# A change to a kernel

A Trainium2 kernel in Tile. Each change is traced through the code before it is run; then its result is given, and at the end why.

## The reference

~~~python
import numpy as np
import jax
import jax.numpy as jnp
def _softmax(x, axis=-1):
    return jax.nn.softmax(x, axis=axis)
def _gelu(x):
    return jax.nn.gelu(x, approximate=True)
def _silu(x):
    return jax.nn.silu(x)
def _sigmoid(x):
    return jax.nn.sigmoid(x)
def _layernorm(x, axis=-1, eps=1e-05):
    m = jnp.mean(x, axis=axis, keepdims=True)
    v = jnp.var(x, axis=axis, keepdims=True)
    return (x - m) / jnp.sqrt(v + eps)
def _scatter_add(tgt, idx, src, axis=0):
    return tgt.at[idx].add(src)
def _segment_sum(src, seg, n):
    return jax.ops.segment_sum(src, seg, n)
kernel_name = 'mk_macaron_d1_jaxref_r4_72aa84'
def setup_inputs(seed: int=0):
    np.random.seed(seed)
    _w = jnp.asarray
    def _L0_attn_setup():
        import jax, jax.numpy as jnp
        import numpy as np
        B, S, D = (2, 512, 512)
        N_HEADS, N_KV_HEADS = (16, 4)
        HEAD_DIM = D // N_HEADS
        def _apply_rope(xh, positions):
            Dh = xh.shape[-1]
            half = Dh // 2
            freqs = 1.0 / 10000.0 ** (jnp.arange(half, dtype=jnp.float32) / half)
            angles = positions[:, None].astype(jnp.float32) * freqs[None, :]
            cos, sin = (jnp.cos(angles), jnp.sin(angles))
            xp = xh.reshape(*xh.shape[:-1], half, 2)
            x0, x1 = (xp[..., 0], xp[..., 1])
            r0 = x0 * cos - x1 * sin
            r1 = x0 * sin + x1 * cos
            return jnp.stack([r0, r1], axis=-1).reshape(xh.shape)
        key = jax.random.key(seed)
        ks = jax.random.split(key, 5)
        x = jax.random.normal(ks[0], (B, S, D), dtype=jnp.float32)
        W_q = jax.random.normal(ks[1], (D, D), dtype=jnp.float32) * 0.02
        W_k = jax.random.normal(ks[2], (D, N_KV_HEADS * HEAD_DIM), dtype=jnp.float32) * 0.02
        W_v = jax.random.normal(ks[3], (D, N_KV_HEADS * HEAD_DIM), dtype=jnp.float32) * 0.02
        W_o = jax.random.normal(ks[4], (D, D), dtype=jnp.float32) * 0.02
        return {'x': x, 'W_q': W_q, 'W_k': W_k, 'W_v': W_v, 'W_o': W_o}
    _L0_attn_in = _L0_attn_setup()
    def _L0_ffn_setup():
        import jax, jax.numpy as jnp
        import numpy as np
        def _sparsify_2to4(h):
            B, S, I = h.shape
            g = h.reshape(B, S, I // 4, 4)
            a = jnp.abs(g)
            _, idx = jax.lax.top_k(a, 2)
            pos = jnp.arange(4)
            mask = (pos == idx[..., 0:1]) | (pos == idx[..., 1:2])
            return (g * mask.astype(g.dtype)).reshape(B, S, I)
        key = jax.random.key(seed)
        k1, k2, k3, k4 = jax.random.split(key, 4)
        B, S, H, I = (4, 512, 512, 2048)
        x = jax.random.normal(k1, (B, S, H), dtype=jnp.float32)
        w_gate = jax.random.normal(k2, (H, I), dtype=jnp.float32) / np.sqrt(H)
        w_up = jax.random.normal(k3, (H, I), dtype=jnp.float32) / np.sqrt(H)
        w_down = jax.random.normal(k4, (I, H), dtype=jnp.float32) / np.sqrt(I)
        return {'x': x, 'w_gate': w_gate, 'w_up': w_up, 'w_down': w_down}
    _L0_ffn_in = _L0_ffn_setup()
    _d = {'L0_attn_x': _L0_attn_in['x'], 'L0_attn_W_q': _L0_attn_in['W_q'], 'L0_attn_W_k': _L0_attn_in['W_k'], 'L0_attn_W_v': _L0_attn_in['W_v'], 'L0_attn_W_o': _L0_attn_in['W_o'], 'L0_ffn_w_gate': _L0_ffn_in['w_gate'], 'L0_ffn_w_up': _L0_ffn_in['w_up'], 'L0_ffn_w_down': _L0_ffn_in['w_down']}
    _x0 = _d['L0_attn_x']
    _d['L0_attn_x'] = jax.random.normal(jax.random.fold_in(jax.random.key(seed), 1), (8, 512, 512), dtype=_x0.dtype)
    del _x0
    return _d
def reference(L0_attn_x, L0_attn_W_q, L0_attn_W_k, L0_attn_W_v, L0_attn_W_o, L0_ffn_w_gate, L0_ffn_w_up, L0_ffn_w_down):
    def _L0_attn_ref(x, W_q, W_k, W_v, W_o):
        import jax, jax.numpy as jnp
        import numpy as np
        B, S, D = (2, 512, 512)
        N_HEADS, N_KV_HEADS = (16, 4)
        HEAD_DIM = D // N_HEADS
        def _apply_rope(xh, positions):
            Dh = xh.shape[-1]
            half = Dh // 2
            freqs = 1.0 / 10000.0 ** (jnp.arange(half, dtype=jnp.float32) / half)
            angles = positions[:, None].astype(jnp.float32) * freqs[None, :]
            cos, sin = (jnp.cos(angles), jnp.sin(angles))
            xp = xh.reshape(*xh.shape[:-1], half, 2)
            x0, x1 = (xp[..., 0], xp[..., 1])
            r0 = x0 * cos - x1 * sin
            r1 = x0 * sin + x1 * cos
            return jnp.stack([r0, r1], axis=-1).reshape(xh.shape)
        b, s, d = x.shape
        positions = jnp.arange(s)
        rep = N_HEADS // N_KV_HEADS
        Q = (x @ W_q).reshape(b, s, N_HEADS, HEAD_DIM).transpose(0, 2, 1, 3)
        K = (x @ W_k).reshape(b, s, N_KV_HEADS, HEAD_DIM).transpose(0, 2, 1, 3)
        V = (x @ W_v).reshape(b, s, N_KV_HEADS, HEAD_DIM).transpose(0, 2, 1, 3)
        Qr = _apply_rope(Q, positions)
        K_rep = jnp.tile(K, (1, rep, 1, 1))
        V_rep = jnp.tile(V, (1, rep, 1, 1))
        Kr = _apply_rope(K_rep, positions)
        scores = jnp.einsum('bhqd,bhkd->bhqk', Qr, Kr) / HEAD_DIM ** 0.5
        weights = jax.nn.softmax(scores, axis=-1)
        out = jnp.einsum('bhqk,bhkd->bhqd', weights, V_rep)
        out = out.transpose(0, 2, 1, 3).reshape(b, s, d)
        return out @ W_o
    def _L0_ffn_ref(x, w_gate, w_up, w_down):
        import jax, jax.numpy as jnp
        import numpy as np
        def _sparsify_2to4(h):
            B, S, I = h.shape
            g = h.reshape(B, S, I // 4, 4)
            a = jnp.abs(g)
            _, idx = jax.lax.top_k(a, 2)
            pos = jnp.arange(4)
            mask = (pos == idx[..., 0:1]) | (pos == idx[..., 1:2])
            return (g * mask.astype(g.dtype)).reshape(B, S, I)
        h = jax.nn.silu(jnp.einsum('bsh,hi->bsi', x, w_gate)) * jnp.einsum('bsh,hi->bsi', x, w_up)
        h_sparse = _sparsify_2to4(h)
        return jnp.einsum('bsi,ih->bsh', h_sparse, w_down)
    x = L0_attn_x
    x = x + 0.5 * _L0_ffn_ref(_layernorm(x, axis=-1), L0_ffn_w_gate, L0_ffn_w_up, L0_ffn_w_down)
    x = x + _L0_attn_ref(_layernorm(x, axis=-1), L0_attn_W_q, L0_attn_W_k, L0_attn_W_v, L0_attn_W_o)
    x = x + 0.5 * _L0_ffn_ref(_layernorm(x, axis=-1), L0_ffn_w_gate, L0_ffn_w_up, L0_ffn_w_down)
    return x
_drawn_inputs = setup_inputs
def setup_inputs(seed=0):
    import zlib
    import numpy as np
    out = dict(_drawn_inputs(seed))
    spreads = {}
    factors = {'L0_attn_W_q': 8.0, 'L0_attn_W_k': 8.0, 'L0_attn_W_v': 5.002, 'L0_attn_W_o': 5.093}
    for name, (base, spread) in spreads.items():
        noise = np.random.default_rng([zlib.crc32(name.encode()), seed]).standard_normal(out[name].shape)
        drawn = base * np.exp(spread * noise) if base else spread * noise
        out[name] = jnp.asarray(drawn.astype(out[name].dtype))
    for name, factor in factors.items():
        out[name] = (out[name] * factor).astype(out[name].dtype)
    return out
~~~

## The kernel

This version passes the check below. Parts that the changes do not touch are left out, as marked.

~~~python
import math
from collections import deque
from contextlib import ExitStack
from functools import partial
import concourse.bass as bass
import concourse.tile as tile
from concourse import mybir
from concourse._compat import with_exitstack
from concourse.masks import make_identity
FP = mybir.dt.float32
BF = mybir.dt.bfloat16
AF = mybir.ActivationFunctionType
ALU = mybir.AluOpType
AX = mybir.AxisListType
PSUM = bass.MemoryType.PSUM
P = 128
N_HEADS, N_KV, HD = 16, 4, 32
EPS = 1e-5
SWAP = [i ^ 1 for i in range(32)]
QUARTERS = 16
@with_exitstack
def macaron_block(
# ... lines 23 to 33 left out
):
    nc = tc.nc
    B, S, D = x.shape
    ND = D // P
    NT = S // P
    NCH = w_gu.shape[0]
    KV = N_KV * HD
    HALF = S // 2
    const = ctx.enter_context(tc.tile_pool(name="const", bufs=1))
    dram = ctx.enter_context(tc.tile_pool(name="dram", bufs=1, space=bass.MemoryType.DRAM))
    xp = ctx.enter_context(tc.tile_pool(name="xp", bufs=1))
    xtp = ctx.enter_context(tc.tile_pool(name="xtp", bufs=2))
    hp = ctx.enter_context(tc.tile_pool(name="hp", bufs=3))
    ep = ctx.enter_context(tc.tile_pool(name="ep", bufs=2))
    tp = ctx.enter_context(tc.tile_pool(name="tp", bufs=2))
    wgp = ctx.enter_context(tc.tile_pool(name="wgp", bufs=QUARTERS))
    cp = ctx.enter_context(tc.tile_pool(name="cp", bufs=2))
    wdp = ctx.enter_context(tc.tile_pool(name="wdp", bufs=3))
    sp = ctx.enter_context(tc.tile_pool(name="sp", bufs=1))
    wap = ctx.enter_context(tc.tile_pool(name="wap", bufs=1))
    qkvp = ctx.enter_context(tc.tile_pool(name="qkvp", bufs=1))
    pp = ctx.enter_context(tc.tile_pool(name="pp", bufs=2))
    xnp = ctx.enter_context(tc.tile_pool(name="xnp", bufs=4))
    work = ctx.enter_context(tc.tile_pool(name="work", bufs=2))
    small = ctx.enter_context(tc.tile_pool(name="small", bufs=3))
    ps_mm = ctx.enter_context(tc.tile_pool(name="ps_mm", bufs=1, space=PSUM))
    ps_sc = ctx.enter_context(tc.tile_pool(name="ps_sc", bufs=1, space=PSUM))
    ps_acc = ctx.enter_context(tc.tile_pool(name="ps_acc", bufs=1, space=PSUM))
    ctx.enter_context(tc.manual_schedule())
    tokens = []
    for b in range(B):
        between = [dram.tile([S, D], FP, name=f"x{i}_{b}") for i in (1, 2)]
        tokens.append([x[b], *between, out[b]])
    def load_x(b, i):
        xb = xp.tile([P, NT, D], FP, tag="x", name="x")
        for t in range(NT):
            nc.sync.dma_start(out=xb[:, t, :], in_=tokens[b][i][t * P : (t + 1) * P, :])
        return xb
    Q11, Q12, Q22, Q21, S1, S2, S3, S4 = range(8)
    gu_sums = [dram.tile([P, 4, 2, ND // 2, P], FP, name=f"gu_{i}") for i in range(2 * NCH)]
# ... lines 74 to 78 left out
    for block in blocks:
        for i in range(2 * NCH):
            if block == blocks[0]:
                order = Q11, Q12, Q21, Q22, S1, S2, S3, S4
            elif block == blocks[-1] and i >= 2 * NCH - 2:
                order = Q11, Q12, Q21, Q22
            else:
                order = Q11, S1, S2, S4, S3, Q12, Q22
            coming.extend((block, i, q) for q in order)
    quarters = {}
    def load_quarters(*used):
        for key in used:
            del quarters[key]
        while coming and len(quarters) < QUARTERS:
            block, i, q = key = coming.popleft()
            quarters[key] = w = wgp.tile([P, 2, ND // 2, P], FP, tag="w", name="w")
            if q <= Q21:
                nc.sync.dma_start(out=w, in_=w_gu[i // 2, i % 2][:, q])
            elif block != blocks[0]:
                nc.sync.dma_start(out=w, in_=gu_sums[i][:, q - S1])
    xs = {(0, 0): load_x(0, 0)}
    load_quarters()
    ident = const.tile([P, P], FP, name="ident")
    make_identity(nc, ident)
    minus_half = const.tile([P, 1], FP, name="minus_half")
    nc.vector.memset(minus_half, -0.5)
    ones = const.tile([P, P], BF, name="ones")
    nc.vector.memset(ones, 1.0)
    ones32 = const.tile([P, HD], FP, name="ones32")
    nc.vector.memset(ones32, 1.0)
    dummy = const.tile([P, 2], FP, name="dummy")
    nc.vector.memset(dummy, 0.0)
    z = const.tile([P, NT, N_KV, HD], BF, name="z")
    nc.vector.memset(z, 0.0)
    identb = const.tile([P, P], BF, name="identb")
    HEARD, TOLD = 0.2, 0.15
    at = {"pe": 0.0, "dve": 0.0, "act": 0.0}
    urgent, put_off, for_later = deque(), deque(), deque()
    def takes(engine, us, ready=0.0):
        at[engine] = max(at[engine], ready) + us
        return at[engine]
    def pe_heard():
        return at["pe"] + HEARD
    class Later:
        def __init__(self, us, does, ready, queue):
            self.us, self.does, self.ready, self.queue, self.end = us, does, ready, queue, None
        def run(self):
            assert self.queue.popleft() is self
            self.does()
            self.end = takes("dve", self.us, self.ready)
        def fits(self, slack):
            return max(at["dve"], self.ready) + self.us <= at["pe"] + slack
    def later(us, does, ready=None, queue=put_off):
        queue.append(Later(us, does, pe_heard() if ready is None else ready, queue))
        return queue[-1]
    def soon(us, does, ready=None):
        return later(us, does, ready, urgent)
    def ensure(entries):
        for entry in entries:
            while entry.end is None:
                entry.queue[0].run()
        return max((entry.end for entry in entries), default=0.0)
    def when(entries):
        return max((math.inf if entry.end is None else entry.end for entry in entries), default=0.0)
    class Slots:
        def __init__(self, pool, tag, bufs):
            self.pool, self.tag, self.uses = pool, tag, deque([[] for _ in range(bufs)])
        def tile(self, shape, dtype, name):
            self.ready = ensure(self.uses.popleft())
            self.uses.append([])
            return self.pool.tile(shape, dtype, tag=self.tag, name=name)
        def used(self, entry, back=0):
            self.uses[-1 - back].append(entry)
            return entry
    p_slots = Slots(pp, "p", 2)
    w_slots = Slots(work, "w", 2)
    row_slots = Slots(cp, "row", 2)
    corner_slots = Slots(cp, "corner", 2)
    wa_slots = Slots(wap, "wa", 1)
    sc_slots = Slots(ps_sc, "sc", 1)
    acc_slots = Slots(ps_acc, "acc", 1)
    banks = deque([i, [], 0.0] for i in range(3))
    class Bank:
        def __init__(self, shape, name, dtype=FP):
            self.slot = banks.popleft()
            takes("pe", 0.0, max(self.slot[2], ensure(self.slot[1])) + TOLD)
            self.slot[1:] = [], 0.0
            self.tile = ps_mm.tile(shape, dtype, tag=f"mm{self.slot[0]}", name=name)
        def free(self, entries=(), end=0.0):
            self.slot[1:] = list(entries), end
            banks.append(self.slot)
    def copied(dst, src):
        act, dve = max(at["act"], pe_heard()) + 0.6, max(at["dve"], pe_heard()) + 0.62
        if act < dve + 0.2:
            nc.scalar.copy(dst, src)
            return takes("act", 0.6, pe_heard())
        nc.vector.tensor_copy(dst, src)
        return takes("dve", 0.62, pe_heard())
    def function(f):
        nc.scalar.activation(dummy[:, 1:2], dummy[:, 0:1], f)
        takes("act", 1.4)
    def transposed(parts):
        kind = parts[0].dtype
        tr = Bank([P, 4, P], "tr", kind)
        for c, part in enumerate(parts):
            nc.tensor.transpose(tr.tile[:, c, :], part, ident if kind == FP else identb)
        takes("pe", 0.65 if kind == FP else 0.45)
        return tr
    def now():
        return 0.0
    in_xT = []
    def layernorm_t(got, tag, src=None, xb=None):
        xn = []
        for t in range(NT):
            xn.append(xnp.tile([P, D], FP, tag=tag, name="xn"))
            if xb is None:
                nc.sync.dma_start(out=xn[t], in_=src[t * P : (t + 1) * P, :])
        mv = small.tile([P, NT, 2], FP, tag="mv", name="mv")
        rs = small.tile([P, 4, NT], FP, tag="rs", name="rs")
        def moments(t):
            st = small.tile([P, 6], FP, tag="st", name="st")
            nc.vector.bn_stats(out=st, in_=xn[t] if xb is None else xb[:, t, :])
            nc.vector.bn_aggr(out=mv[:, t, :], in_=st)
        def scales(ts):
            at = slice(ts[0], ts[-1] + 1)
            va, r0, q, nb = (rs[:, i, at] for i in range(4))
            nc.gpsimd.tensor_scalar(va, mv[:, at, 1], EPS, None, ALU.add)
            nc.gpsimd.tensor_tensor(r0, va, minus_half.to_broadcast([P, len(ts)]), ALU.pow)
            for _ in range(2):
                nc.gpsimd.tensor_tensor(q, r0, r0, ALU.mult)
                nc.gpsimd.tensor_tensor(q, q, va, ALU.mult)
                nc.gpsimd.tensor_scalar(q, q, -0.5, 1.5, ALU.mult, ALU.add)
                nc.gpsimd.tensor_tensor(r0, r0, q, ALU.mult)
            nc.gpsimd.tensor_tensor(nb, mv[:, at, 0], r0, ALU.mult)
            nc.gpsimd.tensor_scalar(nb, nb, -1.0, None, ALU.mult)
        def normalise(t):
            nc.scalar.activation(xn[t], xn[t], AF.Identity, bias=rs[:, 3, t : t + 1], scale=rs[:, 1, t : t + 1])
            takes("act", 0.82)
        def turn(t):
            if t == 0:
                assert len(in_xT) < 2
                in_xT.append(got)
                got["xT"] = xtp.tile([P, ND, S], FP, tag="xT", name="xT")
            xT = got["xT"]
            tr = transposed([xn[t][:, c * P : (c + 1) * P] for c in range(ND)])
            nc.scalar.copy(xT[:, :, t * P : (t + 1) * P], tr.tile)
            tr.free(end=takes("act", 0.6, pe_heard()))
        def sums():
            xT = got["xT"]
            (b11, b12), (b21, b22) = ([xT[:, 2 * i : 2 * i + 2, j * HALF : (j + 1) * HALF] for j in range(2)] for i in range(2))
            got["sums"] = ts = tp.tile([P, 4, 2, HALF], FP, tag="ts", name="ts")
            got["made"] = [
                later(0.62, partial(nc.vector.tensor_tensor, ts[:, i], a, b, ALU.subtract), at["act"])
                for i, a, b in ((0, b12, b11), (1, b22, ts[:, 0]), (2, b22, b12), (3, b21, ts[:, 1]))
            ]
        if xb is None:
# ... lines 235 to 246 left out
            for t in range(NT):
                normalise(t)
                end = at["act"]
                yield now if t < NT - 1 else lambda: end if len(in_xT) < 2 else None
            for t in range(NT):
                turn(t)
                yield now
            if tag == "xf":
                sums()
        else:
            function(AF.Sqrt)
            for t in range(NT + 1):
                if t < NT:
                    moments(t)
                    va = rs[:, 0, t : t + 1]
                    nc.vector.tensor_scalar(va, mv[:, t, 1:2], EPS, None, ALU.add)
                    nc.scalar.activation(va, va, AF.Sqrt)
                if t:
                    i = t - 1
                    nc.vector.reciprocal(rs[:, 1, i : i + 1], rs[:, 0, i : i + 1])
                    nc.vector.tensor_scalar(
                        xn[i], xb[:, i, :], mv[:, i, 0:1], rs[:, 1, i : i + 1], ALU.subtract, ALU.mult
                    )
                    turn(i)
            function(AF.Silu)
            sums()
    def fill(slack=HEARD):
        while True:
            steps = thin["next"]
            for queue in (urgent, put_off, for_later):
                if queue and queue[0].fits(slack):
                    queue[0].run()
                    break
            else:
                if not steps or max(at["dve"], steps[1]) + steps[0] > at["pe"] + slack:
                    return
                step()
    thin = {"steps": iter(()), "next": None, "halves": 2}
    def keep_two_of_four(h, made, sums=None, halves=(0, 1)):
        thin["halves"] = halves[0]
        def magnitudes(half):
            a = sp.tile([P, 4, HALF], FP, tag="a", name="a")
            nc.scalar.activation(a, h[:, :, half * HALF : (half + 1) * HALF], AF.Abs)
            takes("act", 1.06, at["dve"])
            return a
        yield 0.0, at["pe"] + 2.0
        ensure(made)
        a = magnitudes(halves[0])
        for half in halves:
            hh = h[:, :, half * HALF : (half + 1) * HALF]
            yield 0.7, at["act"]
            m = sp.tile([P, 8, HALF], BF, tag="m", name="m")
            g01, g23, g02, g13, g03, g12, s0, s1 = (m[:, i, :] for i in range(8))
            nc.vector.tensor_tensor(m[:, 0:2, :], a[:, 0:4:2, :], a[:, 1:4:2, :], ALU.is_ge)
            yield 0.72, 0.0
            nc.vector.tensor_tensor(m[:, 2:4, :], a[:, 0:2, :], a[:, 2:4, :], ALU.is_ge)
            yield 0.7, 0.0
            nc.vector.tensor_tensor(g03, a[:, 0, :], a[:, 3, :], ALU.is_ge)
            nc.vector.tensor_tensor(g12, a[:, 1, :], a[:, 2, :], ALU.is_ge)
            if half != halves[-1]:
                a = magnitudes(half + 1)
            yield 0.4, 0.0
            nc.vector.tensor_tensor(s0, g01, g02, ALU.add)
            nc.vector.tensor_tensor(s1, g12, g13, ALU.add)
            yield 0.4, 0.0
            nc.vector.tensor_tensor(s0, s0, g03, ALU.add)
            nc.vector.tensor_tensor(s1, s1, g01, ALU.subtract)
            yield 0.4, 0.0
            nc.vector.tensor_tensor(g02, g02, g12, ALU.add)
            nc.vector.tensor_tensor(g03, g03, g13, ALU.add)
            yield 0.4, 0.0
            nc.vector.tensor_tensor(g02, g23, g02, ALU.subtract)
            nc.vector.tensor_tensor(g03, g03, g23, ALU.add)
            for r, (s, op, n) in enumerate(
                ((s0, ALU.is_ge, 2.0), (s1, ALU.is_ge, 1.0), (g02, ALU.is_ge, 0.0), (g03, ALU.is_le, 1.0))
            ):
                yield 0.36, 0.0
                nc.vector.scalar_tensor_tensor(hh[:, r, :], s, n, hh[:, r, :], op, ALU.mult)
            if sums is not None:
                (h11, h21), (h12, h22) = ([h[:, i::2, :HALF], h[:, i::2, HALF:]] for i in range(2))
                if half == 0:
                    nc.gpsimd.tensor_tensor(sums[:, 2], h11, h12, ALU.add)
                else:
                    nc.gpsimd.tensor_tensor(sums[:, 1], h21, h22, ALU.add)
                    nc.gpsimd.tensor_tensor(sums[:, 0], h11, h22, ALU.add)
                    nc.gpsimd.tensor_tensor(h12, h12, h22, ALU.subtract)
                    nc.gpsimd.tensor_tensor(h21, h21, h11, ALU.subtract)
            thin["halves"] = half + 1
    def step():
        us, ready = thin["next"]
        thin["next"] = next(thin["steps"], None)
        takes("dve", us, ready)
    def need(halves):
        while thin["halves"] < halves and thin["next"]:
            step()
    def begin(steps):
        while thin["next"]:
            step()
        thin["steps"] = steps
        thin["next"] = next(steps)
    gu_made, written = {}, {}
    owed = []
    HD2 = D // 2
    PRODUCTS = (
# ... lines 351 to 358 left out
    SUMS = ("11+22", "12-22", "21-11", "11+12", "21+22")
    combined = {
        (g, name): dram.tile([P, 4, HD2], FP, name=f"wd_{g}_{i}")
# ... lines 362 to 364 left out
    def combine_down():
        for c in range(NCH):
            raw = p_slots.tile([P, 4, D], FP, "raw")
# ... lines 368 to 372 left out
            sums = wa_slots.tile([P, 6, 2, HD2], FP, "sums")
            def combine(i, name, c=c, quarter=quarter, sums=sums):
                op = ALU.add if name[2] == "+" else ALU.subtract
                nc.vector.tensor_tensor(sums[:, i], quarter[name[:2]], quarter[name[3:]], op)
                nc.sync.dma_start(out=combined[c // 2, name][:, c % 2 * 2 : c % 2 * 2 + 2, :], in_=sums[:, i])
# ... lines 378 to 382 left out
    def down_weights(g, name):
        w = wdp.tile([P, 4, HD2], FP, tag="wd", name="wd")
        if (g, name) in combined:
            nc.sync.dma_start(out=w, in_=combined[g, name])
        else:
            i = int(name[0]) - 1
            for q in range(2):
                nc.sync.dma_start(
                    out=w[:, 2 * q : 2 * q + 2, :], in_=w_down[2 * g + q][:, i::2, i * HD2 : (i + 1) * HD2]
                )
        return w
    def ffn(b, final, last):
# ... lines 395 to 397 left out
        def store(xb, ts):
            for t in ts:
                nc.sync.dma_start(out=done[t * P : (t + 1) * P, :], in_=xb[:, t, :])
        def products(hs, g):
            operands = []
            def load():
                if len(operands) < len(PRODUCTS):
                    operands.append(down_weights(g, PRODUCTS[len(operands)][1]))
            def product(i):
                name, _, quarters = PRODUCTS[i]
                y = Bank([P, 2, HD2], "y")
                for t in range(2):
                    for n in range(4):
                        h, e = hs[n // 2]
                        if name in ("11+22", "21+22", "11+12"):
                            part = e[:, ("11+22", "21+22", "11+12").index(name), n % 2, :]
                        else:
                            row, col = int(name[0]) - 1, int(name[1]) - 1
                            part = h[:, 2 * (n % 2) + col, row * HALF : (row + 1) * HALF]
                        nc.tensor.matmul(
                            out=y.tile[:, t, :],
                            lhsT=part[:, t * P : (t + 1) * P],
                            rhs=operands[i][:, n, :],
                            start=(n == 0),
                            stop=(n == 3),
                        )
                takes("pe", 3.69)
                load()
                xb = xs[b, final]
                def add(half, side, sign, ends):
                    to = xb[:, 2 * half : 2 * half + 2, side * HD2 : (side + 1) * HD2]
                    nc.vector.scalar_tensor_tensor(to, y.tile, 0.5 * sign, to, ALU.mult, ALU.add)
                    if ends and g == NCH // 2 - 1 and i >= 5:
                        store(xb, (0, 1) if i == 5 else (2, 3))
                fill()
                y.free([soon(0.62, partial(add, *to, to == quarters[-1])) for to in quarters])
                written[b, final] = y.slot[1]
            for _ in range(3):
                load()
            return [(1 if i < 2 else 2, partial(product, i)) for i in range(len(PRODUCTS))]
        def down(h, w, c, t):
            xb = xs[b, final]
            y = Bank([P, D], "y")
            for r in range(4):
                nc.tensor.matmul(
                    out=y.tile, lhsT=h[:, r, t * P : (t + 1) * P], rhs=w[:, r, :], start=(r == 0), stop=(r == 3)
                )
            takes("pe", 3.62)
            fill()
            nc.vector.scalar_tensor_tensor(xb[:, t, :], y.tile, 0.5, xb[:, t, :], ALU.mult, ALU.add)
            y.free(end=takes("dve", 0.62, pe_heard()))
            if c == NCH - 1:
                store(xb, (t,))
        def hidden(h, i, r, cols):
            n = cols.stop - cols.start
            for m in range(2):
                ps = Bank([P, n], "gu")
                for k in range(ND):
                    w = quarters[(b, final), i, ((Q11, Q12), (Q21, Q22))[r % 2][k // 2]]
                    nc.tensor.matmul(
                        out=ps.tile, lhsT=w[:, m, k % 2, :], rhs=xT[:, k, cols], start=(k == 0), stop=(k == ND - 1)
                    )
                takes("pe", 3.62 * n / S)
                fill()
                if m == 0:
                    nc.scalar.activation(h[:, r, cols], ps.tile, AF.Silu)
                    ps.free(end=takes("act", 0.6, pe_heard()))
                else:
                    nc.vector.tensor_tensor(h[:, r, cols], h[:, r, cols], ps.tile, ALU.mult)
                    ps.free(end=takes("dve", 0.62, max(pe_heard(), at["act"])))
                yield n / S
        def woven(h, i, r, last_one):
            ts = normed[b, final]["sums"]
            b11, b21, b22 = xT[:, 0:2, :HALF], xT[:, 2:4, :HALF], xT[:, 2:4, HALF:]
            def product(bank, q, rhs, first, ready=0.0):
                lhs = quarters[(b, final), i, q]
                takes("pe", 0.0, ready + TOLD)
                for m in range(2):
                    for k in range(2):
                        nc.tensor.matmul(
                            out=bank.tile[:, m, :],
                            lhsT=lhs[:, m, k, :],
                            rhs=rhs[:, k, :],
                            start=(first and m == 0 and k == 0),
                            stop=(k == 1),
                            skip_group_check=True,
                        )
                takes("pe", 1.83)
                if not opens:
                    load_quarters(((b, final), i, q))
                fill()
            def add(to, bank, ready):
                nc.vector.tensor_tensor(to, bank.tile, to, ALU.add)
                return takes("dve", 0.62, max(pe_heard(), ready))
            row = row_slots.tile([P, 2, S], FP, "row")
            corner = corner_slots.tile([P, 2, HALF], FP, "corner")
            left, right = row[:, :, :HALF], row[:, :, HALF:]
            x = Bank([P, 2, HALF], "x")
            product(x, Q11, b11, True)
            end = copied(left, x.tile)
            yield 0.5
            takes("pe", 0.0, ensure(normed[b, final].pop("made", ())) + TOLD)
            v = Bank([P, 2, HALF], "v")
            product(v, S1, ts[:, 0], True, ensure(gu_made.pop(i, ())))
            at_corner = copied(corner, v.tile)
            yield 0.5
            product(x, S2, ts[:, 1], False, end)
            end = at_right = copied(right, x.tile)
            yield 0.5
            product(v, S4, b22, False, at_corner)
            v.free(end=add(right, v, at_right))
            yield 0.5
            product(x, S3, ts[:, 2], False, end)
            end = add(corner, x, at_corner)
            nc.scalar.activation(h[:, r + 1, HALF:], corner[:, 0, :], AF.Silu)
            takes("act", 0.4, end)
            multiply = partial(nc.vector.tensor_tensor, h[:, r + 1, HALF:], h[:, r + 1, HALF:], corner[:, 1, :], ALU.mult)
            corner_slots.used(later(0.36, multiply, at["act"]))
            yield 0.5
            z = Bank([P, 2, HALF], "z")
            product(z, Q12, b21, True)
            at_left = add(left, z, 0.0)
            z.free(end=at_left)
            yield 0.5
            product(x, Q22, ts[:, 3], False, end)
            nc.scalar.activation(h[:, r + 1, :HALF], x.tile[:, 0, :], AF.Silu)
            takes("act", 0.38, pe_heard())
            multiply = partial(nc.vector.tensor_tensor, h[:, r + 1, :HALF], h[:, r + 1, :HALF], x.tile[:, 1, :], ALU.mult)
            last_one[:] = [soon(0.36, multiply, at["act"])]
            x.free(last_one)
            nc.scalar.activation(h[:, r, :], row[:, 0, :], AF.Silu)
            takes("act", 0.62, at_left)
            multiply = partial(nc.vector.tensor_tensor, h[:, r, :], h[:, r, :], row[:, 1, :], ALU.mult)
            last_one += [row_slots.used(later(0.65, multiply, at["act"]))]
            yield 0.5
        def combine_gu(i):
            w = [quarters[(b, final), i, q] for q in range(8)]
            def one(j, a, b, op):
                nc.vector.tensor_tensor(w[j], a, b, op)
                nc.sync.dma_start(out=gu_sums[i][:, j - S1], in_=w[j])
            gu_made[i] = [
                later(0.62, partial(one, j, w[a], w[b], op), at["pe"], for_later)
                for j, a, b, op in (
                    (S1, Q21, Q22, ALU.add),
                    (S2, S1, Q11, ALU.subtract),
                    (S3, Q11, Q21, ALU.subtract),
                    (S4, Q12, S2, ALU.subtract),
                )
            ]
        opens = (b, final) == blocks[0]
        hs, last_one = [], []
        for c in range(NCH):
            plain = last and c >= NCH - 2
            h = hp.tile([P, 4, S], FP, tag="h", name="h")
            if plain:
                w_plain = p_slots.tile([P, 4, D], FP, "w_plain")
                nc.sync.dma_start(out=w_plain, in_=w_down[c])
                e = None
            else:
                e = ep.tile([P, 3, 2, HALF], FP, tag="e", name="e")
            def some(n, needed=True):
                for halves, y in owed[:n]:
                    if needed:
                        need(halves)
                    y()
                    yield 1
                del owed[:n]
# ... lines 565 to 603 left out
    def attention(b):
        ensure(written[b, 0])
        wa = wa_slots.tile([P, ND, D + 2 * KV], FP, "wqkv")
# ... lines 607 to 610 left out
        cs = p_slots.tile([P, 4, S], FP, "cs")
# ... lines 612 to 615 left out
        qT = qkvp.tile([P, ND, S], FP, tag="qT", name="qT")
        kT = qkvp.tile([P, S], FP, tag="kT", name="kT")
        v = qkvp.tile([P, NT, KV], FP, tag="v", name="v")
        def projected(dst, col, scale):
# ... lines 620 to 626 left out
            sw = w_slots.tile([P, S], FP, "sw")
# ... lines 628 to 656 left out
        vps.free(end=takes("act", 0.6, pe_heard()))
        wo = wa_slots.tile([P, ND, D + 2 * KV], FP, "wo")
        nc.sync.dma_start(out=wo[:, :, :D], in_=w_o.rearrange("(c p) n -> p c n", p=P))
        yield partial(when, of_k + of_q[0])
        def scores(c, t, nm):
            sc = sc_slots.tile([P, N_KV, S], FP, "sc")
            for kv, rows in enumerate(heads):
                nc.tensor.matmul(
                    out=sc[:, kv, :], lhsT=qT[rows, c, t * P : (t + 1) * P], rhs=kT[rows, :], start=True, stop=True
                )
            takes("pe", 1.15)
            for kv in range(N_KV):
                one = partial(nc.vector.tensor_reduce, nm[:, t, kv : kv + 1], sc[:, kv, :], AX.X, ALU.max, negate=True)
                found = soon(0.6, one)
            return [sc_slots.used(found)]
        def in_pieces(nm):
            def pieces():
                nc.vector.tensor_copy(z[:, :, :, 0], nm)
                for i in (1, 2):
                    nc.vector.tensor_tensor(nm, nm, z[:, :, :, i - 1], ALU.subtract)
                    nc.vector.tensor_copy(z[:, :, :, i], nm)
            return [soon(1.15, pieces)]
        def pieces_by_row():
            tr = transposed([z[:, t, :, :].rearrange("p h d -> p (h d)") for t in range(NT)])
            mT = small.tile([P, S], BF, tag="mT", name="mT", bufs=1)
            nc.scalar.copy(mT, tr.tile.rearrange("p t q -> p (t q)"))
            tr.free(end=takes("act", 0.6, pe_heard()))
            return mT
        def exponentials(c, t, mT):
            st = sc_slots.tile([P, N_KV, S], FP, "st")
            p = p_slots.tile([P, N_KV, S], FP, "p")
# ... lines 688 to 691 left out
            for kv in range(N_KV):
                rows = slice(kv * HD, kv * HD + 3)
                nc.tensor.matmul(out=st[:, kv, :], lhsT=ones[rows, :], rhs=mT[rows, :], start=False, stop=True)
            takes("pe", 1.45)
            function(AF.Exp)
            nc.scalar.activation(p, st, AF.Exp)
            end = takes("act", 1.88, max(pe_heard(), p_slots.ready + 0.1))
            function(AF.Silu)
            return p, end
        def weighted(t, ops, p):
            for kv, rows in enumerate(heads):
                nc.tensor.matmul(
                    out=ops[rows, :], lhsT=v[:, t, rows], rhs=p[:, kv, :], start=(t == 0), stop=(t == NT - 1)
                )
            takes("pe", 1.1)
        def summed(p, before):
            if before is None:
                return []
            for kv in range(N_KV):
                made = later(0.6, partial(nc.vector.tensor_tensor, p[:, kv], p[:, kv], before[:, kv], ALU.add))
            return [p_slots.used(p_slots.used(made), 1)]
        def divided(c, ops, p, sums):
            ensure(sums)
            den = Bank([P, S], "den")
            for kv, rows in enumerate(heads):
                nc.tensor.matmul(out=den.tile[rows, :], lhsT=ones32, rhs=p[:, kv, :], start=True, stop=True)
            takes("pe", 1.6)
            rT = w_slots.tile([P, S], FP, "rT")
            nc.scalar.activation(rT, den.tile, AF.Ln)
            den.free(end=takes("act", 1.9, pe_heard()))
            nc.scalar.activation(rT, rT, AF.Exp, scale=-1.0)
            takes("act", 1.95)
            function(AF.Silu)
            made = later(0.65, partial(nc.vector.tensor_tensor, qT[:, c, :], ops, rT, ALU.mult), at["act"])
            return [acc_slots.used(w_slots.used(made))]
        def maxima():
            return small.tile([P, NT, N_KV], FP, tag="nm", name="nm")
        nm = maxima()
        ensure(of_k + of_q[0])
        for t in range(NT):
            found = scores(0, t, nm)
            yield partial(when, found)
        pieces = in_pieces(nm)
        yield partial(when, pieces)
        last, end = None, 0.0
        for c in range(ND):
            ensure(pieces)
            mT = pieces_by_row()
            turned = at["act"]
            nm = maxima()
            p = before = None
            found, sums = [], []
            for t in range(NT):
                if t:
                    if t == 1:
                        ops = acc_slots.tile([P, S], FP, "ops")
                    weighted(t - 1, ops, p)
                if c + 1 < ND:
                    found = scores(c + 1, t, nm)
                if t:
                    sums = summed(p, before)
                elif last is not None:
                    out_of = divided(*last)
                yield partial(lambda f, turned: max(when(f), turned), found, turned)
# ... lines 756 to 759 left out
            if c + 1 < ND:
                pieces = in_pieces(nm)
            last = (c, ops, p, summed(p, before))
            yield partial(when, pieces + last[3])
        xts = []
        for t in range(NT):
            xts.append(xnp.tile([P, D], FP, tag="xa", name="xt"))
            nc.sync.dma_start(out=xts[t], in_=tokens[b][1][t * P : (t + 1) * P, :])
        out_of = divided(*last)
        yield partial(when, out_of)
        ensure(out_of)
        for t, xt in enumerate(xts):
            y = Bank([P, D], "y")
            for k in range(ND):
                nc.tensor.matmul(
                    out=y.tile, lhsT=qT[:, k, t * P : (t + 1) * P], rhs=wo[:, k, :D], start=(k == 0), stop=(k == ND - 1)
                )
            takes("pe", 3.65)
            fill()
            def add(t=t, xt=xt, y=y):
                nc.vector.tensor_tensor(xt, y.tile, xt, ALU.add)
                nc.sync.dma_start(out=tokens[b][2][t * P : (t + 1) * P, :], in_=xt)
            made = [soon(0.62, add)]
            y.free(made)
            if t == NT - 1:
                ensure(made)
            yield now
    normed = {(b, i): {} for b in range(B) for i in range(2)}
    WIDTH = 7 * NCH + 7 * NCH // 2
    NORM = 5 + 2 * NT
    ATTENTION = NORM + ND + 2 + NT + 1 + ND * (2 * NT + 1) + 1 + NT
    def place(b, i):
        return WIDTH * blocks.index((b, i))
    sides = [(9, 25, 3 * NCH, combine_down, None, None)]
    for b, i in blocks[1:]:
        stage = partial(layernorm_t, normed[b, i], "xf", tokens[b][2 * i])
        sides.append((place(b, i) - 15, place(b, i) - 2, NORM, stage, ("attention", b) if i else None, None))
    before = 0
    for b in range(B):
        left = place(B - 1, 1) - 13 - before
        first = max(before, place(b, 0) + WIDTH + 16)
        if first % WIDTH > 17:
            first += WIDTH - first % WIDTH
        last = min(place(b, 1) - 13, max(before + left / (B - b), first + 1.4 * WIDTH))
        assert last - first > ATTENTION * 0.8
        sides.append((first, last, ATTENTION, partial(attention, b), ("attention", b - 1) if b else None, ("attention", b)))
        before = last
    sides.sort(key=lambda s: s[0])
    for _ in layernorm_t(normed[0, 0], "xf", xb=xs[0, 0]):
        pass
    nc.scalar.copy(identb, ident)
    LATE = 3.0
    n, running, past = 6.5, [], {None}
    def start():
        for side in list(sides):
            first, last, steps, stage, needs, name = side
            if first <= n and needs in past:
                sides.remove(side)
                pace = (last - first) / steps
                running.append({"due": first, "pace": pace, "left": steps, "stage": stage(), "ready": now})
                running[-1]["name"] = name
    def go_on(side):
        side["left"] -= 1
        side["due"] += side["pace"]
        side["ready"] = next(side["stage"])
        fill()
        if not side["left"]:
            assert next(side["stage"], None) is None
            running.remove(side)
            past.add(side["name"])
    for b, i in blocks:
        while "sums" not in normed[b, i]:
            start()
            go_on(next(side for side in running if side["ready"]() is not None))
        for groups in ffn(b, i, (b, i) == blocks[-1]):
            n += groups
            start()
            for side in list(running):
                ready = side["ready"]()
                if n > side["due"] and ready is not None and (ready + TOLD <= at["pe"] or n > side["due"] + LATE):
                    go_on(side)
    for halves, y in owed:
        need(halves)
        y()
    assert not put_off and not urgent and not for_later
def _rope_tables(seq):
    import numpy as np
    half = HD // 2
    freqs = np.float32(1.0) / np.float32(10000.0) ** (np.arange(half, dtype=np.float32) / np.float32(half))
    angles = np.arange(seq, dtype=np.float32)[None, :] * np.repeat(freqs, 2)[:, None]
    sign = np.where(np.arange(HD) % 2 == 0, np.float32(-1), np.float32(1))[:, None]
    tables = np.stack([np.cos(angles), sign * np.sin(angles)])
    return np.ascontiguousarray(np.tile(tables, (1, P // HD, 1)).astype(np.float32))
def kernel(**inputs):
# ... lines 854 to 856 left out
    def given(name):
        return np.asarray(inputs[name])
    x = given("L0_attn_x")
    B, S, D = x.shape
    def by_groups(w):
        w = w.reshape(2, D // (2 * P), P, w.shape[1] // (4 * P), P, 2, 2)
        return w.transpose(3, 5, 6, 0, 2, 1, 4)
# ... lines 864 to 878 left out
    for name, a in laid_out.items():
        a = np.ascontiguousarray(a)
        arrays[f"in_{name}"] = a
        args.append(nc.dram_tensor(f"in_{name}", a.shape, mybir.dt.from_np(a.dtype), kind="ExternalInput").ap())
    args.append(nc.dram_tensor("out_0", (B, S, D), FP, kind="ExternalOutput").ap())
# ... lines 884 to 888 left out
~~~

## The check

Each version is built for the chip and then run in the instruction-level simulator with its race detector on. The run must end, and the outputs must be finite and agree with the reference within bounds. A version can fail by a data race, a semaphore race, a deadlock, NaN or inf, wrong values, a read of memory that it has not written, or a refusal by the build. The simulator fills memory that was never written with NaN and refuses most reads of bytes that still belong to an earlier tile. Tile gives a tile its slot at its first write; tiles of one tag take their slots in the order in which the code first writes them, while other ready work may be reordered; a deadlock over slots is found when the kernel is built.

## Change 1, to the kernel above

~~~diff
--- before.py
+++ after.py
@@ -107,7 +107,7 @@
     ones32 = const.tile([P, HD], FP, name="ones32")
     nc.vector.memset(ones32, 1.0)
     dummy = const.tile([P, 2], FP, name="dummy")
-    nc.vector.memset(dummy, 0.0)
+    nc.vector.memset(dummy, 1.0)
     z = const.tile([P, NT, N_KV, HD], BF, name="z")
     nc.vector.memset(z, 0.0)
     identb = const.tile([P, P], BF, name="identb")
@@ -174,9 +174,12 @@
             return takes("act", 0.6, pe_heard())
         nc.vector.tensor_copy(dst, src)
         return takes("dve", 0.62, pe_heard())
+    table = [None]
     def function(f):
-        nc.scalar.activation(dummy[:, 1:2], dummy[:, 0:1], f)
-        takes("act", 1.4)
+        if table[0] != f:
+            table[0] = f
+            nc.scalar.activation(dummy[:, 1:2], dummy[:, 0:1], f)
+            takes("act", 1.4)
     def transposed(parts):
         kind = parts[0].dtype
         tr = Bank([P, 4, P], "tr", kind)
@@ -278,23 +281,26 @@
                     queue[0].run()
                     break
             else:
-                if not steps or max(at["dve"], steps[1]) + steps[0] > at["pe"] + slack:
+                if not steps:
+                    return
+                ready = steps[1] if isinstance(steps[1], float) else steps[1]()
+                if max(at["dve"], ready) + steps[0] > at["pe"] + slack:
                     return
                 step()
     thin = {"steps": iter(()), "next": None, "halves": 2}
     def keep_two_of_four(h, made, sums=None, halves=(0, 1)):
         thin["halves"] = halves[0]
-        def magnitudes(half):
+        def magnitudes(half, ready):
             a = sp.tile([P, 4, HALF], FP, tag="a", name="a")
             nc.scalar.activation(a, h[:, :, half * HALF : (half + 1) * HALF], AF.Abs)
-            takes("act", 1.06, at["dve"])
+            takes("act", 1.06, ready)
             return a
-        yield 0.0, at["pe"] + 2.0
+        yield 0.0, lambda: when(made)
         ensure(made)
-        a = magnitudes(halves[0])
+        a = magnitudes(halves[0], ensure(made) + TOLD)
         for half in halves:
             hh = h[:, :, half * HALF : (half + 1) * HALF]
-            yield 0.7, at["act"]
+            yield 0.7, at["act"] + HEARD
             m = sp.tile([P, 8, HALF], BF, tag="m", name="m")
             g01, g23, g02, g13, g03, g12, s0, s1 = (m[:, i, :] for i in range(8))
             nc.vector.tensor_tensor(m[:, 0:2, :], a[:, 0:4:2, :], a[:, 1:4:2, :], ALU.is_ge)
@@ -303,14 +309,15 @@
             yield 0.7, 0.0
             nc.vector.tensor_tensor(g03, a[:, 0, :], a[:, 3, :], ALU.is_ge)
             nc.vector.tensor_tensor(g12, a[:, 1, :], a[:, 2, :], ALU.is_ge)
-            if half != halves[-1]:
-                a = magnitudes(half + 1)
+            taken = at["dve"]
             yield 0.4, 0.0
             nc.vector.tensor_tensor(s0, g01, g02, ALU.add)
             nc.vector.tensor_tensor(s1, g12, g13, ALU.add)
             yield 0.4, 0.0
             nc.vector.tensor_tensor(s0, s0, g03, ALU.add)
             nc.vector.tensor_tensor(s1, s1, g01, ALU.subtract)
+            if half != halves[-1]:
+                a = magnitudes(half + 1, taken + TOLD)
             yield 0.4, 0.0
             nc.vector.tensor_tensor(g02, g02, g12, ALU.add)
             nc.vector.tensor_tensor(g03, g03, g13, ALU.add)
@@ -334,8 +341,8 @@
             thin["halves"] = half + 1
     def step():
         us, ready = thin["next"]
+        takes("dve", us, ready if isinstance(ready, float) else 0.0)
         thin["next"] = next(thin["steps"], None)
-        takes("dve", us, ready)
     def need(halves):
         while thin["halves"] < halves and thin["next"]:
             step()
@@ -460,6 +467,7 @@
                 takes("pe", 3.62 * n / S)
                 fill()
                 if m == 0:
+                    function(AF.Silu)
                     nc.scalar.activation(h[:, r, cols], ps.tile, AF.Silu)
                     ps.free(end=takes("act", 0.6, pe_heard()))
                 else:
@@ -509,26 +517,28 @@
             yield 0.5
             product(x, S3, ts[:, 2], False, end)
             end = add(corner, x, at_corner)
-            nc.scalar.activation(h[:, r + 1, HALF:], corner[:, 0, :], AF.Silu)
-            takes("act", 0.4, end)
-            multiply = partial(nc.vector.tensor_tensor, h[:, r + 1, HALF:], h[:, r + 1, HALF:], corner[:, 1, :], ALU.mult)
-            corner_slots.used(later(0.36, multiply, at["act"]))
             yield 0.5
+            function(AF.Silu)
             z = Bank([P, 2, HALF], "z")
             product(z, Q12, b21, True)
             at_left = add(left, z, 0.0)
             z.free(end=at_left)
             yield 0.5
             product(x, Q22, ts[:, 3], False, end)
+            function(AF.Silu)
             nc.scalar.activation(h[:, r + 1, :HALF], x.tile[:, 0, :], AF.Silu)
             takes("act", 0.38, pe_heard())
             multiply = partial(nc.vector.tensor_tensor, h[:, r + 1, :HALF], h[:, r + 1, :HALF], x.tile[:, 1, :], ALU.mult)
-            last_one[:] = [soon(0.36, multiply, at["act"])]
+            last_one[:] = [soon(0.36, multiply, at["act"] + HEARD)]
             x.free(last_one)
             nc.scalar.activation(h[:, r, :], row[:, 0, :], AF.Silu)
             takes("act", 0.62, at_left)
             multiply = partial(nc.vector.tensor_tensor, h[:, r, :], h[:, r, :], row[:, 1, :], ALU.mult)
-            last_one += [row_slots.used(later(0.65, multiply, at["act"]))]
+            last_one += [row_slots.used(later(0.65, multiply, at["act"] + HEARD))]
+            nc.scalar.activation(h[:, r + 1, HALF:], corner[:, 0, :], AF.Silu)
+            takes("act", 0.4, end)
+            multiply = partial(nc.vector.tensor_tensor, h[:, r + 1, HALF:], h[:, r + 1, HALF:], corner[:, 1, :], ALU.mult)
+            last_one += [corner_slots.used(later(0.36, multiply, at["act"] + HEARD))]
             yield 0.5
         def combine_gu(i):
             w = [quarters[(b, final), i, q] for q in range(8)]
@@ -696,7 +706,6 @@
             function(AF.Exp)
             nc.scalar.activation(p, st, AF.Exp)
             end = takes("act", 1.88, max(pe_heard(), p_slots.ready + 0.1))
-            function(AF.Silu)
             return p, end
         def weighted(t, ops, p):
             for kv, rows in enumerate(heads):
@@ -717,11 +726,12 @@
                 nc.tensor.matmul(out=den.tile[rows, :], lhsT=ones32, rhs=p[:, kv, :], start=True, stop=True)
             takes("pe", 1.6)
             rT = w_slots.tile([P, S], FP, "rT")
+            function(AF.Ln)
             nc.scalar.activation(rT, den.tile, AF.Ln)
-            den.free(end=takes("act", 1.9, pe_heard()))
+            den.free(end=takes("act", 0.6, pe_heard()))
+            function(AF.Exp)
             nc.scalar.activation(rT, rT, AF.Exp, scale=-1.0)
-            takes("act", 1.95)
-            function(AF.Silu)
+            takes("act", 0.65)
             made = later(0.65, partial(nc.vector.tensor_tensor, qT[:, c, :], ops, rT, ALU.mult), at["act"])
             return [acc_slots.used(w_slots.used(made))]
         def maxima():
@@ -787,6 +797,7 @@
     normed = {(b, i): {} for b in range(B) for i in range(2)}
     WIDTH = 7 * NCH + 7 * NCH // 2
     NORM = 5 + 2 * NT
+    WEIGHTS = [0.5] * (NORM + ND + 2) + [0.7] * (NT + 1) + [0.9] * (ND * (2 * NT + 1) + 1) + [0.5] * NT
     ATTENTION = NORM + ND + 2 + NT + 1 + ND * (2 * NT + 1) + 1 + NT
     def place(b, i):
         return WIDTH * blocks.index((b, i))
@@ -815,12 +826,13 @@
             first, last, steps, stage, needs, name = side
             if first <= n and needs in past:
                 sides.remove(side)
-                pace = (last - first) / steps
+                weights = WEIGHTS if steps == ATTENTION else [1.0] * steps
+                pace = [(last - first) / sum(weights) * w for w in weights]
                 running.append({"due": first, "pace": pace, "left": steps, "stage": stage(), "ready": now})
                 running[-1]["name"] = name
     def go_on(side):
         side["left"] -= 1
-        side["due"] += side["pace"]
+        side["due"] += side["pace"].pop(0)
         side["ready"] = next(side["stage"])
         fill()
         if not side["left"]:
~~~

### Trace

1. The diff, hunk by hunk.
 - `dummy` ([P, 2], SBUF) is filled with 1.0 instead of 0.0.
 - `function(f)` gains a cache, `table`, and writes `dummy[:, 1:2]` only when `f` changes.
 - `fill` accepts a callable as a step's ready time.
 - In `keep_two_of_four`, `magnitudes` takes a ready time, the first yield is `lambda: when(made)`, and the second half's `a` (pool `sp`, tag `a`, one slot) is made later.
 - `step` books its time before advancing the generator.
 - `hidden` and `woven` call `function(AF.Silu)`. The corner's Silu and multiply move to the end of `woven` and join `last_one`.
 - `exponentials` and `divided` drop the return to Silu; `divided` primes Ln and Exp.
 - `WEIGHTS` and a list-valued `pace` change when side steps run.

2. `dummy`. Which functions now reach it? Sqrt, Silu, Exp and, newly, Ln. With 0.0 in column 0, Ln would give -inf in column 1; `nc.vector.memset(dummy, 1.0)` makes it ln 1 = 0, sqrt 1 = 1 and exp 1 = 2.72. The source column is written before any call, and column 1 is never read.

3. The cache. Could an activation run with the wrong table because a dummy call was skipped? `function` only issues an ordinary ACTIVATE into `dummy`. The Trainium skill (ScalarE: Activation LUTs) says a missing function gives wrong values silently, but that a compiler pass puts a load before each activation needing one. The real Silu, Exp and Ln instructions keep their own function argument, so skipping a priming call affects cost alone. In `table[0] = f` the list is mutated, so no nonlocal name is needed.

4. The callable ready time. `steps[1]` is a float or the lambda: the later yields give `0.0` or `at["act"] + HEARD`, and `at` starts with floats. The lambda yields inf while an entry has `end is None`; then `max(...) + 0.0 > at["pe"] + slack` holds and `fill` returns. Can the steps then starve for ever? `need` and `begin` call `step` without that test, and `step` replaces a callable by 0.0. The generator then runs `ensure(made)`, which pops the queues up to each entry. No build loop spins.

5. Reordering inside `step`. `takes` runs first, then `next`. The generator never calls `step`, so it is not re-entered. `taken = at["dve"]` is read on resumption and is only an estimate.

6. Tag `a`, one slot. First half: `a` is read by the two paired is_ge instructions, then by `g03` and `g12`. The new order is: those four readers, yield, two adds, yield, add and subtract, then `a = magnitudes(half + 1, ...)`. All four readers of the old tile are issued before the new tile's first write, as before. After the loop turns, `yield 0.7` precedes the new `a`'s first read, and its ACT write was issued two yields earlier. The new read of `h` covers the second half, whose multiplies were ensured at the start. Tag `m` is requested again only after the four masking instructions of the first half.

7. The corner. Old: Silu into `h[:, r + 1, HALF:]` right after the S3 product, with the multiply in `put_off`. New: both follow the row's multiply. Does anything overwrite `corner` meanwhile? Only this `woven` writes its tile: `copied(corner, v.tile)` and `add(corner, x, at_corner)`, both issued earlier. The z and Q22 products write banks, `left` and `h`. The new Silu therefore reads finished data, and `end` is still the value from `add(corner, ...)`: Q12 uses `at_left`, and nothing between reassigns `end`.

8. Does the slot bookkeeping still match? `corner_slots.used` appends to `uses[-1]`. It now sits beside `row_slots.used`, which already relied on its tile being the newest at that place, and both tiles are allocated together at the top of `woven`. With two buffers, the third `woven` pops the first's list and runs its multiply before the new tile is written.

9. Is the corner multiply issued before thinning reads `h`? Formerly it preceded the row's multiply in `put_off`, so ensuring the row's entry ran it. Now it is behind the row's, and that cover is gone. It is replaced by `last_one += [corner_slots.used(...)]`, so `ensure(made)` covers it. For the first pair of rows (r = 0), its three entries precede those of r = 2 in the same FIFO queues, so ensuring the latter runs them. The call that passes `made` lies in the omitted lines. If it is the live list, replacement by newer entries still forces the older ones through the FIFO; a copy taken after `woven` holds all three.

10. `x.free(last_one)` copies the list while it holds only the `soon` entry, the only deferred reader of that bank. Later additions do not enter the bank's list, and none reads the bank.

11. The `h` slot. The first write of a woven `h` moves from the corner's Silu to `h[:, r + 1, :HALF]`, which is later. The readers of the tile three back are issued no later relative to it. Tag order is unchanged.

12. `divided`. `den` is read by the Ln activation and then freed; the shorter `end` is an estimate, while the bank's actual dependency comes from the tile. `rT` is written by Ln, rewritten by Exp in place, and read by the deferred multiply guarded by `w_slots.used`.

13. Paces. NT = ND = 4, so NORM = 13. The `WEIGHTS` length is 13 + 4 + 2 = 19, plus 5, plus 4·9 + 1 = 37, plus 4: 65. ATTENTION is 13 + 4 + 2 + 4 + 1 + 36 + 1 + 4 = 65. `pop(0)` runs once per `go_on`, and `left` starts at the same count, so the list empties exactly. Other sides use `[1.0] * steps`; NORM is 13, and with NCH = 4 the combine side has 12, neither equal to 65.

14. Can the new pace put attention on top of another user of `p_slots`? `w_plain` appears only in the last block, and `while "sums" not in normed[b, i]` completes that block's normalisation, which needs the last attention in `past`. `first` values are unchanged, so `written[b, 0]` still exists when attention starts. `summed`'s back index of 1 is therefore undisturbed.

15. The closing `assert not put_off ...`: the last woven corner entry is in `last_one` and is run by thinning before its products. Omitted lines could hide another use of `last_one`, but nothing printed depends on its length.

16. Weighing. No printed path leaves a read unissued, a slot reused early or a list exhausted. The riskiest access is the corner multiply into `h` after losing its queue position, closed by its addition to `last_one` and `ensure(made)`. The forecast is a pass, with residual doubt over the omitted call to `keep_two_of_four`.

Verdict before the run: it passes the check (chance of passing: 90 in 100).

### Result

The version passed the check. It also gave the right result on a Trainium2 chip.

## Why change 1 passed

A near version produced NaN or inf:

~~~text
NonfiniteError: dt.float32@dummy_180_set:[[2, 128], [1, 1]]_acted has 128 nonfinite elements, 100%
~~~

From that version to this one:

~~~diff
--- before.py
+++ after.py
@@ -108,5 +108,5 @@
     nc.vector.memset(ones32, 1.0)
     dummy = const.tile([P, 2], FP, name="dummy")
-    nc.vector.memset(dummy, 0.0)
+    nc.vector.memset(dummy, 1.0)
     z = const.tile([P, NT, N_KV, HD], BF, name="z")
     nc.vector.memset(z, 0.0)
@@ -519,6 +519,5 @@
             end = add(corner, x, at_corner)
             yield 0.5
-            if i % 2 == 0 or at["act"] < at["pe"]:
-                function(AF.Silu)
+            function(AF.Silu)
             z = Bank([P, 2, HALF], "z")
             product(z, Q12, b21, True)
~~~

The place that could most easily have broken is the new priming call before Ln. `divided` now runs `function(AF.Ln)`, which computes `nc.scalar.activation(dummy[:, 1:2], dummy[:, 0:1], f)`. In the kernel before the change, `function` was called in the printed lines only with Sqrt, Silu and Exp, all finite at 0.0, so `nc.vector.memset(dummy, 0.0)` did no harm there. Ln of 0 is -inf.

The line that keeps it right is `nc.vector.memset(dummy, 1.0)`: Ln gives 0, and Sqrt, Silu and Exp stay finite at 1.

The near version kept the 0.0. Its message names a tensor of `dummy`, with 128 nonfinite elements, 100%, and the suffix `_acted`. That fits one column of [P, 2] written by an activation on all 128 partitions. The message does not name the function, but the kernel before the change passed with 0.0, and Ln is the only function newly sent through `dummy`. The other hunk only makes a Silu call unconditional, and Silu is finite at 0. Column 1 is never read in the printed code, so the check stopped on an intermediate value, not on an output.

The rule comes from the check, which a version can fail by NaN or inf, and from the message, which shows it for an activation's result; the fill value comes from the code. The corner's moved multiply is held by its entry in `last_one` and `ensure(made)`, provided that the left-out call passes `last_one` as `made`.

The trace in hindsight. Step 2 decided it: it named Ln as the new function, -inf at 0.0 and 0 at 1.0, which is what the near version's message bears out.

Step 16 ranks the corner multiply as the riskiest access; the near version shows the dummy's fill was at least as close to a failure, and step 2 had closed it.

Step 6 miscounts: the ACT write of the new `a` is issued six yields before that `yield 0.7` (two of 0.4 and four of 0.36), not two; its conclusion about the order stands.

Step 13 recounts to 65 for both the list and ATTENTION. Its "with NCH = 4" matches 2048 / 512, though the shape of `w_gu` is set in left-out lines. Steps 9 and 15 rested on the left-out call that passes `made`; the pass settles that doubt for the simulator, and the chip result was right too.

To carry over. When a change sends a new function through a dummy activation that only warms a table, evaluate that function at the dummy's fill value, because this check rejects inf in an activation's result even if nothing reads it.
